# A change to a kernel

A Trainium2 kernel in raw Bass. Each change is traced through the code before it is run; then its result is given, and at the end why.

## The inputs

From the reference program:

~~~python
kernel_name = 'mk_sandwich_d1_jaxref_r4_d6cbc8'
~~~

The reference program's inputs, by name, type and shape:

~~~text
L0_attn_x: float32 [4, 1024, 256]
L0_attn_W_in: float32 [512, 256]
L0_attn_conv_w: float32 [256, 3]
L0_attn_W_x: float32 [96, 256]
L0_attn_W_dt: float32 [256, 64]
L0_attn_b_dt: float32 [256]
L0_attn_A_log: float32 [256, 16]
L0_attn_D_param: float32 [256]
L0_attn_W_C: float32 [256, 16]
L0_attn_W_out: float32 [256, 256]
L0_ffn_gate_w: float32 [8, 256]
L0_ffn_W1: float32 [8, 256, 1024]
L0_ffn_b1: float32 [8, 1024]
L0_ffn_W2: float32 [8, 1024, 256]
L0_ffn_b2: float32 [8, 256]
L0_ffn_sW1: float32 [256, 1024]
L0_ffn_sb1: float32 [1024]
L0_ffn_sW2: float32 [1024, 256]
L0_ffn_sb2: float32 [256]
~~~

## The kernel

This version passes the check below. Parts that the changes do not touch are left out, as marked.

~~~python
import itertools
from contextlib import ExitStack
import concourse.bass as bass
from concourse import mybir
T, D, F, E, NB, TB = 4096, 256, 1024, 8, 4, 1024
NC, TC = 8, 512
NTOK = T // 128
ROUND_END = [3, 5, 8]
NR = len(ROUND_END)
ROUND = [range(4 * a, 4 * b) for a, b in zip([0] + ROUND_END, ROUND_END)]
WIDE = max(map(len, ROUND))
TILES = [-(-(2 * TC * n - E * 255) // 256) for n in ROUND_END]
NT = TILES[-1]
NHALF = (2 * T - 256 * NT + E * 127) // 128
NHALF += NHALF % 2
NDUO = NHALF // 2
NUNIT = NT + NHALF
LROWS = E * (T // 128) + NHALF
MOST = max(NHALF, *(b - a for a, b in zip([0] + TILES, TILES)))
CI, CT, CO, CM8, CBASE, CFIRST, CIOTA, CMH, CEP = 0, 128, 256, 264, 272, 280, 288, 312, 316
CW = 317
AHEAD = 8
NA, NS = 9, 8
NY = 2
FIRST_POST, LAST_POST, FIRST_PREP, LAST_PREP = 0, 27, 0, 27
LATE = 5
NGEN, NALL = 5, 8
SBUF_END = 229376
def routed_order():
    order = [("t", m) for m in range(TILES[-2])]
    tiles, duos = [("t", m) for m in range(TILES[-2], NT)], [("d", m) for m in range(NDUO)]
    while tiles or duos:
        order += tiles[:1] + duos[:1]
        tiles, duos = tiles[1:], duos[1:]
    return order
ROUTED = routed_order()
def round_of(group):
    kind, m = group
    return NR - 1 if kind == "d" else next(r for r in range(NR) if m < TILES[r])
def units(group):
    kind, m = group
    return [m] if kind == "t" else [NT + 2 * m, NT + 2 * m + 1]
def columns(group):
    kind, m = group
    first = 2 * m if kind == "t" else 2 * NT + 2 * m
    return [first, first + 1]
SET = 3
SETS = [ROUTED[a:b] for a, b in zip([0] + TILES, TILES[:-1])]
SETS += [ROUTED[a:a + SET] for a in range(TILES[-2], len(ROUTED), SET)]
SET_OF = {group: n for n, groups in enumerate(SETS) for group in groups}
def timetable():
    rows, groups, agenda = [], [], []
    use, posted, open_uses = itertools.count(), set(), set()
    now, room_for, listed = [0], [NGEN], [0]
    def say(*row):
        rows.append(row)
        if row[0] in TAKING:
            open_uses.add(row[-1])
        elif row[0] in GIVING:
            open_uses.discard(used(row[0], row[1:]))
    def later(n, *row):
        agenda.append((now[0] + n, row))
    def tick():
        now[0] += 1
        due = [row for at, row in agenda if at <= now[0]]
        agenda[:] = [(at, row) for at, row in agenda if at > now[0]]
        for row in due:
            say(*row)
        fetch()
    def room():
        while len(open_uses) > room_for[0] - (2 if past[0] else 3):
            yield
    def normalised(kind, i, split):
        say("stats", kind, i)
        yield
        yield
        say("normal", kind, i, split)
        yield
        yield
    def crossed(step, i):
        g0, g1 = next(use), next(use)
        say(step, i, 0, g0)
        yield
        say(step, i, 1, g1)
        say(step + "_out", i, 0, g0)
        yield
        say(step + "_out", i, 1, g1)
        yield
# ... lines 89 to 164 left out
    def decay_until(m):
        while decayed[0] < min(m, 32 * NC):
            say("decay", *divmod(decayed[0], 32))
            decayed[0] += 1
    def main(i):
        if i == 0:
            say("spread", 0, 0)
        for k in range(32):
            m = 32 * i + k
            decay_until(m + AHEAD + 1 if k > LAST_PREP else min(m + AHEAD + 1, 32 * i + 32))
            if k % 2 == 0 and m + 2 < 32 * NC:
                say("spread", *divmod(m // 2 + 1, 16))
            if k % 2 == 0:
                say("mult", i, k // 2)
            say("scan", i, k)
            yield
# ... lines 181 to 281 left out
    def ready(n):
        if n < listed[0]:
            chunks = min(ROUND_END[round_of(ROUTED[n])], LATE)
            if any(("s", i, q) not in summed for i in range(chunks) for q in range(2)):
                return False
        return (n < listed[0] and all(now[0] >= ready_at.get(key, 1 << 30)
                                      for key in [("rows", n), ("w1", units(ROUTED[n])[0])]))
    def take(group):
        groups.append(group)
        return len(groups) - 1
    def up(n, direct):
        held = None
        for u in range(4):
# ... lines 295 to 306 left out
    def down(n, direct):
        yield from room()
        g = next(use)
        for p in range(4):
            say("down", n, p, g)
            yield
        if direct:
            say("down_out", n, g)
        else:
            later(3, "down_out", n, g)
        summed.add(groups[n])
        if groups[n][0] != "s":
            downed.update(units(groups[n]))
            later(2 if direct else 5, "scatter", n)
        elif groups[n][1] < LATE:
            later(2 if direct else 5, "store", n)
    def turn(s):
        yield from room()
        g = next(use)
        say("turn", s, g)
        yield
        if room_for[0] == NGEN:
            yield
        say("turn_out", s, g)
        turned[0] += 1
# ... lines 332 to 360 left out
    ended, past, summed = [False], [False], set()
    def direct():
        def pick():
            if waiting_s:
                group = waiting_s.pop(0)
            elif ready(taken[0]):
                group = ROUTED[taken[0]]
# ... lines 368 to 393 left out
    def part(side, n):
        for _ in range(n):
            next(side, None)
    def length(gen):
        n = sum(1 for _ in gen)
        rows.clear()
        posted.clear()
        open_uses.clear()
        waiting_s.clear()
        agenda.clear()
        return n
    n_prep, n_post = length(prep(1)), length(post(1))
    use = itertools.count()
    beside = pairs()
    routing = (step for r in range(NR) for step in route(r))
    for _ in prep(0):
# ... lines 410 to 414 left out
        for k, _ in enumerate(main(i)):
# ... lines 416 to 432 left out
    for _ in beside:
# ... lines 434 to 439 left out
    for n, _ in enumerate(last):
# ... lines 441 to 449 left out
    for n, _ in enumerate(beside):
# ... lines 451 to 461 left out
    for n, _ in enumerate(beside):
        tick()
        chunk, whole = divmod(done, 2)
# ... lines 465 to 467 left out
    for _ in final:
        pass
    return rows, groups
def finishing(say):
    for i in range(NC):
        say("stats", 4, i)
        yield
        if i:
            say("normal", 4, i - 1, False)
        if i:
            say("result", i - 1)
        yield
    say("normal", 4, NC - 1, True)
    say("result", NC - 1)
TAKING = {"xT", "nT", "xc", "z", "dbc", "dt", "cmat", "wout", "logit", "count", "turn", "up", "down"}
GIVING = {"xT_out", "nT_out", "xc_out", "z_out", "dbc_out", "dt_sum", "yadd", "gated", "lg_out",
          "place", "turn_out", "up_out", "down_out"}
TOP, WEIGH, PLACE = 14, 3, 7
CARRIES = 10
SELECTED = [19 * (r + 1) for r in range(NR)] + [19 * NR + 16]
def used(step, a):
    return a[2] if step == "up_out" else a[-1]
def taps(i, c):
    return 6 * i + 3 * c - 1 if i else c + 1
def emptied(step, a):
    i, n = (*a, 0, 0)[:2]
    if step in ("xT", "nT", "z"):
        return step + "_out", 2 * i + n + 1
    if step == "xc":
        return ("xc_out", taps(i, n)) if i else ("conv", 2 * n + 2)
    if step == "dbc":
        return ("bp_out", i + 1) if i else ("dbc_out", 1)
    if step == "dt":
        return "dt_done", 2 * i + n + 1
    if step == "cmat":
        return "yadd", 2 * i + n + 1
    if step == "wout":
        return "gated", 2 * i + n + 1
    if step == "logit":
        return "lg_out", i + 1
    if step == "count":
        return "place", PLACE * (i + 1)
    if step == "turn":
        return "turn_out", i + 1
    if step == "up":
        return "up_out", 4 * i + n + 1
    if step == "down" and n == 3:
        return "down_out", i + 1
def banks():
    where, turns, before, held, last, at, size = {}, {}, {}, set(), {}, -1, NGEN
    for step, *a in PLAN:
        if step == "widen":
            size = NALL
        elif step in TAKING and a[-1] not in where:
            g = a[-1]
            assert len(held) < size
            at = (at + 1) % size
            while at in held:
                at = (at + 1) % size
            held.add(at)
            if at in last:
                before[g], turns[g] = EMPTIED[last[at]], turns[last[at]] + 1
            else:
                before[g], turns[g] = ("scan", 32 * NC) if at >= NGEN else None, 1
            where[g], last[at] = at, g
        elif step in GIVING:
            held.discard(where[used(step, a)])
    return where, turns, before
PLAN, GROUPS = timetable()
EMPTIED = {row[-1]: e for row in PLAN if (e := emptied(row[0], row[1:]))}
BANK, TURN, BEFORE = banks()
NTH = {group: n for n, group in enumerate(GROUPS)}
DOWN = {row[1]: row[3] for row in PLAN if row[0] == "down"}
TURNED = {row[1]: row[2] for row in PLAN if row[0] == "turn"}
APART = sum(row[0] == "gelu" for row in PLAN)
assert all(row[1] < APART for row in PLAN if row[0] == "gelu")
SLOT = {(row[1], row[2]): row[3] for row in PLAN if row[0] == "fetch"}
FILLED = {}
for (w, unit), slot in SLOT.items():
    FILLED[w, unit] = 1 + sum(k[0] == w and SLOT[k] == slot for k in FILLED)
GROUP_OF = {unit: n for n, group in enumerate(GROUPS) if group[0] != "s" for unit in units(group)}
UNIT_ROUND = {unit: round_of(group) for group in ROUTED for unit in units(group)}
def stored():
    value, slot = {}, {(routed, k): 0 for routed in (False, True) for k in range(NY)}
    for n, group in enumerate(GROUPS):
        routed = group[0] != "s"
        slot[routed, n % NY] += 32 if routed else 16 if group[1] < LATE else 0
        value[n] = slot[routed, n % NY]
    return value, [slot[True, k] for k in range(NY)]
STORED, ALL_STORED = stored()
def act_tiles(split):
    return (0, 2) if split else range(4)
def build(nc, x, x_edge, W_inT, conv_w, W_xT, W_dtT, b_dt, A_log, D_param, W_CT, W_outT, gate_wT,
          W1, b1, W2, b2, sW1, sb1, sW2, sb2, cst, sel, vals, pads, out):
    f32, bf16, i32, u32 = mybir.dt.float32, mybir.dt.bfloat16, mybir.dt.int32, mybir.dt.uint32
    ALU, ACT, AX = mybir.AluOpType, mybir.ActivationFunctionType, mybir.AxisListType
    x1_d = nc.dram_tensor("x1_d", [T, D], f32, kind="Internal").ap()
    xn_d = nc.dram_tensor("xn_d", [T, D], f32, kind="Internal").ap()
    acc_d = nc.dram_tensor("acc_d", [T + 128, D], f32, kind="Internal").ap()
    list_d = nc.dram_tensor("list_d", [LROWS * 128, 3], f32, kind="Internal").ap()
    lists = list_d.rearrange("(r p) w -> p r w", p=128)
    with ExitStack() as ctx:
        at = [nc.sbuf_base + -nc.sbuf_base % 32]
        def put(name, shape, dt=f32):
            n = 2 if dt == bf16 else 4
            for s in shape[1:]:
                n *= s
            a = nc.alloc_sbuf_tensor_at(name, shape, dt, offset=at[0]).ap()
            at[0] += n + -n % 32
            return a
        def sem(name):
            return ctx.enter_context(nc.semaphore(name))
        def rows8(a):
            return a.rearrange("(j p) d -> p j d", p=128)
        C = put("C", [128, CW])
        SEL = put("SEL", [96, 16], bf16)
# ... lines 584 to 587 left out
        VAL = put("VAL", [128, 64, 3])
# ... lines 589 to 600 left out
        sb2t = put("sb2t", [128, D])
# ... lines 602 to 605 left out
        ID = put("ID", [128, 2 * NT + NHALF, 3])
        R = put("R", [128, 4 * 8 * WIDE])
        pr, oh1, oh2, eq = (R[:, 8 * WIDE * i:8 * WIDE * (i + 1)].rearrange("p (j e) -> p j e", e=8) for i in range(4))
        pos, ge = pr, R[:, 8 * WIDE:8 * WIDE + 8 * MOST].rearrange("p (k e) -> p k e", e=8)
        M = put("M", [128, WIDE + 1, 8])
# ... lines 611 to 617 left out
        scale = put("scale", [128, 3, 2, 2, 4])
# ... lines 619 to 627 left out
        G = [put(f"G{i}", [128, 2, 256]) for i in range(2)]
        XT = [put(f"XT{i}", [128, 2, 256]) for i in range(2)]
        bb1 = [put(f"bb1{i}", [128, 8]) for i in range(2)]
        bb2 = [put(f"bb2{i}", [128, D]) for i in range(2)]
        weights = at[0]
        w1 = [put(f"w1{i}", [128, 2, F]) for i in range(2)]
        w2 = [put(f"w2{i}", [128, 8, D]) for i in range(2)]
# ... lines 635 to 647 left out
        A = [put(f"A{i}", [128, 512]) for i in range(NA)]
        states = at[0]
        S0 = [[put(f"Ssum{i}{c}", [128, 512]) for c in range(2)] for i in range(2)]
        S = put("S", [128, NS, 512])
# ... lines 652 to 655 left out
        at[0] = weights
        hx, hxT = put("hx", [128, 256]), put("hxT", [128, 2, 8])
        at[0] = decays
        xa = [put(f"xa{i}", [128, 4, 256]) for i in range(1, 5)]
        assert at[0] <= states
        at[0] = states
        xa = [None] + xa + [put(f"xa{i}", [128, 4, 256]) for i in range(5, NC)]
        at[0] = kept
# ... lines 664 to 670 left out
        at[0] = weights
        ACC = [put(f"ACC{n}", [128, 2, 256]) for n in range(16)]
        assert at[0] <= kept
        PSUM = ctx.enter_context(nc.psum_tensor("psum", [128, 8 * 512], f32))
        PS = [PSUM[:, 512 * i:512 * i + 512] for i in range(8)]
        BB, UB = PS[0:2], PS[2]
        full = [sem(f"full{i}") for i in range(NALL)]
# ... lines 678 to 694 left out
        spread, decay, mult, scan, nsum = sem("spread"), sem("decay"), sem("mult"), sem("scan"), sem("nsum")
        carried = sem("carried")
        ymul, yadd, gated = sem("ymul"), sem("yadd"), sem("gated")
        x1p, x1v = sem("x1_by_pool"), sem("x1_by_dve")
        got_xr = [sem(f"got_xr{i}") for i in range(2)]
        st_x1, st_xn = sem("stored_x1"), sem("stored_xn")
        nT_out, lg_out = sem("nT_out"), sem("lg_out")
        up_out, gelu, down_out = sem("up_out"), sem("gelu"), sem("down_out")
        padded, got_val, acc_set, added = sem("padded"), sem("got_val"), sem("acc_set"), sem("bias_added")
        top, soft, weigh, place, select = (sem(n) for n in ("top2", "soft", "weigh", "place", "select"))
        tabled = [sem(f"tabled{i}") for i in range(NR)]
        got_id = [sem(f"got_id{i}") for i in range(len(SETS))]
        got_g = [sem(f"got_g{i}") for i in range(2)]
        got_w = {w: [sem(f"got_{w}{i}") for i in range(4)] for w in ("w1", "w2")}
        turn_out = sem("turn_out")
        st_y, st_sh = ([sem(f"stored_{k}{i}") for i in range(NY)] for k in "ys")
        got_l = [sem(f"got_l{i}") for i in range(NC)]
        got_acc = [sem(f"got_acc{i}") for i in range(NC)]
        resd = sem("result")
        st_out = [sem(f"stored_out{i}") for i in range(4)]
        emptying = {"xT_out": xT_out, "nT_out": nT_out, "xc_out": xc_out, "z_out": z_out,
                    "bp_out": bp_out, "conv": conv, "dbc_out": dbc_out, "dt_done": dt_done, "yadd": yadd, "gated": gated, "lg_out": lg_out,
                    "place": place, "turn_out": turn_out, "up_out": up_out, "down_out": down_out, "scan": scan}
        def bank(g):
            return PS[(3 + BANK[g]) % 8]
        def xrows(i):
            return x[i // 2][TC * (i % 2):TC * (i % 2) + TC, :]
        def act_normals(kind, i):
            return 4 * (i + 1) - (2 if i >= (0 if kind == 1 else NC - 1) else 0)
        def wait_stored(eng, n):
            if n >= 0:
                eng.wait_ge((st_sh if GROUPS[n][0] == "s" else st_y)[n % NY], STORED[n])
        def wait_ids(eng, group):
            n = SET_OF[group]
            eng.wait_ge(got_id[n], 16 * sum(len(units(g)) for g in SETS[n]))
        def wait_weights(eng, w, unit):
            eng.wait_ge(got_w[w][SLOT[w, unit]], 32 * FILLED[w, unit])
        def less_high(eng, i):
            eng.wait_ge(dbc_out, i + 1)
            eng.wait_ge(bp_out, i + 1)
            eng.wait_ge(xT_out, 2 * i + 2)
            eng.tensor_tensor(bp32, dbc[i % 2][0:64, :], bst[i % 2][0:64, :], ALU.subtract).then_inc(mid, 1)
        def less_mid(eng, i):
            eng.wait_ge(mid_out, i + 1)
            eng.tensor_tensor(bp32[0:32, :], bp32[0:32, :], bst[i % 2][0:32, :], ALU.subtract).then_inc(low, 1)
        def times_x(eng, i, c):
            eng.wait_ge(dt_done, 2 * i + c + 1)
            eng.wait_ge(xs_done, 2 * i + c + 1)
            if i >= 2:
                eng.wait_ge(mult, 32 * (i - 1))
            eng.tensor_tensor(us[i % 2][:, c, :], dts[i % 2][:, c, :], xs[i % 2][:, c, :], ALU.mult).then_inc(u_done, 1)
        block = ctx.enter_context(nc.Block())
        @block.tensor
        def _(eng):
            def take(g):
                if BEFORE[g] is not None:
                    name, value = BEFORE[g]
                    eng.wait_ge(emptying[name], value)
                return bank(g)
            for step, *a in PLAN:
                if step == "xT":
# ... lines 756 to 762 left out
                    for j in range(4):
                        t = eng.transpose(ps[:, 128 * j:128 * j + 128], xnb[:, j, 128 * c:128 * c + 128], ident)
                    t.then_inc(full[BANK[g]], 1)
                elif step == "xc":
                    i, c, g = a
# ... lines 768 to 776 left out
                    for k in range(2):
                        t = eng.matmul(ps, wxz[:, k, 128 * c:128 * c + 128], xnT[:, k, :], start=k == 0, stop=k == 1)
                    t.then_inc(full[BANK[g]], 1)
                    if i == 0 and c == 1:
                        eng.wait_ge(edge_tc, 1)
# ... lines 782 to 786 left out
                elif step == "z":
                    i, q, g = a
                    ps = take(g)
                    for j in range(2):
                        for k in range(2):
                            t = eng.matmul(ps[:, 256 * j:256 * j + 256],
                                           xnT[:, k, 128 * (2 * q + j):128 * (2 * q + j) + 128],
                                           wxz[:, k, 256:512], start=k == 0, stop=k == 1)
                    t.then_inc(full[BANK[g]], 1)
                elif step == "dbc":
                    i, g = a
# ... lines 798 to 801 left out
                    for k in range(2):
                        t = eng.matmul(ps, wx[:, k, :], xs[i % 2][:, k, :], start=k == 0, stop=k == 1)
                    t.then_inc(full[BANK[g]], 1)
                elif step == "dt":
                    i, c, g = a
# ... lines 807 to 881 left out
                elif step == "up":
# ... lines 883 to 905 left out
                    else:
# ... lines 907 to 912 left out
                        for f in range(4):
                            for k in range(2):
                                t = eng.matmul(ps[:, 128 * f:128 * f + 128],
                                               w1[SLOT["w1", unit]][:, k, 128 * (f0 + f):128 * (f0 + f) + 128],
                                               XT[at % 2][:, k, 128 * half:128 * half + 128], start=k == 0, stop=k == 1)
                    t.then_inc(full[BANK[g]], 1)
                elif step == "down":
                    n, part, g = a
                    kind, *what = GROUPS[n]
                    k = part // 2
                    if part == 0:
                        take(g)
                        if n < APART:
                            eng.wait_ge(gelu, n + 1)
                        else:
                            eng.wait_ge(up_out, 4 * n + 4)
                    w = s2
                    if kind != "s":
                        unit = units(GROUPS[n])[k if kind == "d" else 0]
                        w = w2[SLOT["w2", unit]]
                        if part == 0 or kind == "d" and part == 2:
                            wait_weights(eng, "w2", unit)
                    for f in range(4 * (part % 2), 4 * (part % 2) + 4):
                        t = eng.matmul(bank(g)[:, 256 * k:256 * k + 256], hT[n % 2][:, f, 128 * k:128 * k + 128],
                                       w[:, f, :], start=f == 0, stop=f == 7)
                    if part == 3:
                        t.then_inc(full[BANK[g]], 1)
        @block.vector
        def _(eng):
            def into(kind, i, j):
                if kind == 4:
                    return ACC[2 * i + j // 2][:, j % 2, :]
                return {1: xnb, 2: gb, 3: nb}[kind][:, j, :]
            def of(kind, i, j):
                if kind == 4:
                    return ACC[2 * i + j // 2][:, j % 2, :]
                return {1: xnb, 2: gb, 3: gb}[kind][:, j, :]
            def apply(kind, i):
                eng.wait_ge(nmd[kind], i + 1)
                for j in (1, 3):
                    eng.tensor_scalar(into(kind, i, j), of(kind, i, j), rs[kind][i % 2][:, j:j + 1],
                                      nm[kind][i % 2][:, j:j + 1], ALU.mult, ALU.add).then_inc(normv[kind], 1)
            read = None
            done = {}
            def one(s, i):
                i.then_inc(s, 1)
                done[s] = done.get(s, 0) + 1
                eng.wait_ge(s, done[s])
            def over_e(v, n=8):
                return v.unsqueeze(2).to_broadcast([128, n, 8])
            def over_j(v, n=8):
                return v.unsqueeze(1).to_broadcast([128, n, 8])
            def best(score, m, oh, w):
                one(top, eng.reduce_max(m[:, 0:w], score, axis=AX.X))
                one(top, eng.tensor_tensor(eq[:, 0:w, :], score, over_e(m[:, 0:w], w), ALU.is_equal))
                one(top, eng.tensor_tensor(eq[:, 0:w, :], eq[:, 0:w, :], over_j(iom8, w), ALU.mult))
                one(top, eng.tensor_reduce(ix[:, 0:w], eq[:, 0:w, :], axis=AX.X, op=ALU.min))
                one(top, eng.tensor_tensor(oh, over_e(ix[:, 0:w], w), over_j(iom8, w), ALU.is_equal))
            for step, *a in PLAN:
                if step == "stats":
                    kind, b = a
                    n = 4
                    for j in range(n):
# ... lines 976 to 982 left out
                            else:
                                eng.wait_ge(x1p, 2 * b + j // 2 + 1)
                        elif kind == 4 and j % 2 == 0:
                            if b < LATE:
                                eng.wait_ge(got_acc[b], 32)
                            else:
                                eng.wait_ge(down_out, NTH["s", b, j // 2] + 1)
                        if j == 0 and read:
                            eng.wait_ge(*read)
                        i = eng.bn_stats(stats[:, j, :], of(kind, b, j))
                    i.then_inc(statd[kind], 1)
                    eng.wait_ge(statd[kind], 2 * b + 1)
                    if b >= 2:
# ... lines 996 to 1046 left out
                elif step == "dbc_out":
                    i, g = a
                    if i == 0:
                        eng.wait_ge(full[BANK[g]], TURN[g])
                        eng.tensor_copy(dbc[0], bank(g)).then_inc(dbc_out, 1)
                elif step == "mid":
                    i, = a
# ... lines 1054 to 1059 left out
                elif step == "dt_out":
                    i, c, g = a
                    if i == 0:
                        eng.wait_ge(full[BANK[g]], TURN[g])
                        eng.tensor_scalar(dts[0][:, c, :], bank(g), bdt[:, c:c + 1], 0.0, ALU.add, ALU.max).then_inc(relu, 1)
                elif step == "u":
                    i, c = a
# ... lines 1067 to 1166 left out
                elif step == "place":
                    r, g = a
                    w, first = len(ROUND[r]), 2 * ROUND[r].start
                    p, o1, o2 = pos[:, 0:w, :], oh1[:, 0:w, :], oh2[:, 0:w, :]
                    eng.wait_ge(full[BANK[g]], TURN[g])
                    one(place, eng.tensor_tensor(p, over_j(filled, w),
                                                 bank(g)[:, 0:8 * w].rearrange("p (j e) -> p j e", e=8), ALU.add))
# ... lines 1174 to 1211 left out
                elif step == "turn_out":
                    n, g = a
                    eng.wait_ge(full[BANK[g]], TURN[g])
                    if n >= 2:
                        eng.wait_ge(up_out, 4 * NTH[ROUTED[n - 2]] + 4)
                    eng.tensor_copy(XT[n % 2].rearrange("p c t -> p (c t)"), bank(g)).then_inc(turn_out, 1)
                elif step == "down_out":
                    n, g = a
                    kind, *what = GROUPS[n]
                    eng.wait_ge(full[BANK[g]], TURN[g])
                    if n == 0:
                        eng.wait_ge(got_s, 64)
                    if kind == "s" and what[0] >= LATE:
                        i, q = what
                        eng.wait_ge(got_acc[i], 32)
                        to = ACC[2 * i + q]
                        eng.tensor_tensor(to.rearrange("p j d -> p (j d)"), to.rearrange("p j d -> p (j d)"), bank(g),
                                          ALU.add).then_inc(down_out, 1)
                    else:
                        wait_stored(eng, n - NY)
                        if kind != "s":
                            wait_ids(eng, GROUPS[n])
                        for k in range(2):
                            bias = sb2t
                            if kind != "s":
                                unit = units(GROUPS[n])[k if kind == "d" else 0]
                                wait_weights(eng, "w2", unit)
                                bias = bb2[SLOT["w2", unit]]
                            t = eng.tensor_tensor(y[n % NY][:, k, :], bias, bank(g)[:, 256 * k:256 * k + 256], ALU.add)
                            if kind != "s":
                                t.then_inc(added, 1)
                        if kind != "s":
                            at = ROUTED.index(GROUPS[n])
                            for k, col in enumerate(columns(GROUPS[n])):
                                eng.wait_ge(added, 2 * at + k + 1)
                                t = eng.tensor_scalar(y[n % NY][:, k, :], y[n % NY][:, k, :], ID[:, col, 2:3], None, ALU.mult)
                        t.then_inc(down_out, 1)
                elif step == "result":
                    i, = a
                    for q in range(2):
                        n = 2 * i + q
                        if i == NC - 1:
# ... lines 1254 to 1260 left out
        def _(eng):
            def exp_ln():
                eng.preload_act_table_set("natural_log_exp_and_others")
            def evacuate(g):
                eng.wait_ge(full[BANK[g]], TURN[g])
                return bank(g)
            exp_ln()
            eng.wait_ge(got_v, 96)
            eng.activation(nea, nea, ACT.Exp).then_inc(nea_exp, 1)
            for step, *a in PLAN:
                if step == "normal":
# ... lines 1272 to 1279 left out
                    for j in act_tiles(both):
# ... lines 1281 to 1285 left out
                        eng.activation(to, of, ACT.Identity, bias=nm[kind][n][:, j:j + 1],
                                       scale=rs[kind][n][:, j:j + 1]).then_inc(norma[kind], 1)
                elif step == "xT_out":
                    i, c, g = a
# ... lines 1290 to 1296 left out
                elif step == "xc_out":
# ... lines 1298 to 1303 left out
                    for k, to in [(1, xs[i % 2]), (0, us[i % 2]), (2, dts[i % 2])][:None if i else 1]:
                        eng.activation(to[:, c, :], ps, ACT.Identity, scale=cw[:, c, k:k + 1]).then_inc(xc_out, 1)
                elif step == "z_out":
                    i, q, g = a
# ... lines 1308 to 1311 left out
                elif step == "silu":
# ... lines 1313 to 1317 left out
                    for c in range(2):
                        e, t, k = (i - 1, 0, 0) if i % 2 else (i + 1, 511, 2)
                        eng.wait_ge(conv, 4 * i + 2 * c + 2)
                        eng.activation(xs[i % 2][:, c, t:t + 1], edge[:, c, e:e + 1], ACT.Identity,
                                       bias=xs[i % 2][:, c, t:t + 1], scale=cw[:, c, k:k + 1]).then_inc(edged, 1)
                        eng.wait_ge(edged, 2 * i + c + 1)
                        eng.activation(xs[i % 2][:, c, :], xs[i % 2][:, c, :], ACT.Silu).then_inc(xs_done, 1)
# ... lines 1325 to 1349 left out
                elif step == "dt_out":
# ... lines 1351 to 1354 left out
                    if i:
                        eng.activation(dts[i % 2][:, c, :], ps, ACT.Relu, bias=bdt[:, c:c + 1]).then_inc(dt_out, 1)
                        eng.wait_ge(dt_out, 4 * i + 2 * c - 1)
                    else:
                        eng.wait_ge(relu, c + 1)
                    eng.activation(ps, ps, ACT.Abs, bias=bdt[:, c:c + 1]).then_inc(dt_out, 1)
                elif step == "softplus":
                    i, *gs = a
                    for c in range(2):
                        eng.wait_ge(dt_out, 4 * i + 2 * c if i else c + 1)
                        eng.activation(bank(gs[c]), bank(gs[c]), ACT.Exp, scale=-1.0).then_inc(softp, 1)
                    for c in range(2):
                        eng.wait_ge(softp, 4 * i + c + 1)
                        eng.activation(bank(gs[c]), bank(gs[c]), ACT.Ln, bias=1.0).then_inc(softp, 1)
                elif step == "decay":
                    i, k = a
# ... lines 1371 to 1376 left out
                    if m >= NA:
                        eng.wait_ge(scan, m - NA + 1)
                    eng.activation(A[m % NA], dts[i % 2][:, c, :], ACT.Exp, scale=nea[:, c, n:n + 1]).then_inc(decay, 1)
                elif step == "nT_out":
                    i, c, g = a
                    ps = evacuate(g)
                    if i >= 3 and c == 0:
                        eng.wait_ge(up_out, 4 * NTH["s", i - 3, 1] + 4)
                        eng.wait_ge(lg_out, i - 2)
                    eng.copy(nT[i % 3][:, c, :], ps).then_inc(nT_out, 1)
# ... lines 1387 to 1395 left out
                elif step == "up_out":
# ... lines 1397 to 1400 left out
                    if n >= 2 and u == 0:
                        eng.wait_ge(full[BANK[DOWN[n - 2]]], TURN[DOWN[n - 2]])
                    if kind == "d":
                        k, f0 = u // 2, 4 * (u % 2)
# ... lines 1405 to 1409 left out
                    else:
                        bias = sb1t
                        if kind == "t":
                            wait_weights(eng, "w1", what[0])
                            bias = bb1[SLOT["w1", what[0]]]
                        elif n == 0 and u == 0:
                            eng.wait_ge(got_s, 64)
                        for f in range(2):
                            t = eng.activation(hT[n % 2][:, 2 * u + f, :], ps[:, 256 * f:256 * f + 256], fn,
                                               bias=bias[:, 2 * u + f:2 * u + f + 1])
                    t.then_inc(up_out, 1)
                elif step == "gelu":
                    n, last = a
                    eng.wait_ge(up_out, 4 * n + 4)
                    eng.activation(hT[n % 2], hT[n % 2], ACT.Gelu).then_inc(gelu, 1)
                    if last:
                        exp_ln()
        @block.gpsimd
        def _(eng):
            eng.wait_ge(got_c, 16)
            for step, *a in PLAN:
# ... lines 1431 to 1477 left out
                elif step == "scan":
                    i, k = a
                    n, c = k // 2, k % 2
                    s = 30 * i + k - 2
                    eng.wait_ge(scan, 32 * i + k + 1)
                    if i % 2 == 0 and n == 0:
                        eng.tensor_copy(carry[:, k:k + 1], S0[i % 2][c][:, 511:512]).then_inc(carried, 1)
# ... lines 1485 to 1505 left out
                elif step == "table":
                    r, n = a
                    if n == 0:
                        eng.wait_ge(place, PLACE * (r + 1))
                        if r == 0:
                            eng.wait_ge(padded, 16)
# ... lines 1512 to 1517 left out
                elif step == "gather":
                    n, = a
                    r = round_of(ROUTED[n])
                    wait_ids(eng, ROUTED[n])
                    eng.wait_ge(st_xn, 16 * ROUND_END[r])
                    if n >= 2:
                        eng.wait_ge(full[BANK[TURNED[n - 2]]], TURN[TURNED[n - 2]])
                    for k, col in enumerate(columns(ROUTED[n])):
                        eng.indirect_dma_start(
                            G[n % 2][:, k, :], None, xn_d[0:TC * ROUND_END[r], :],
                            bass.IndirectOffsetOnAxis(ap=ID[:, col, 0:1].bitcast(u32), axis=0),
                        ).then_inc(got_g[n % 2], 16)
                elif step == "scatter":
                    n, = a
                    eng.wait_ge(down_out, n + 1)
                    at, r = ROUTED.index(GROUPS[n]), round_of(GROUPS[n])
                    if at:
                        wait_stored(eng, NTH[ROUTED[at - 1]])
                    else:
                        eng.wait_ge(acc_set, 16)
                    if at == 0 or round_of(ROUTED[at - 1]) < r:
                        for i in range(min(ROUND_END[r], LATE)):
                            for q in range(2):
                                wait_stored(eng, NTH["s", i, q])
                    for k, col in enumerate(columns(GROUPS[n])):
                        if k and GROUPS[n][0] == "d":
                            eng.wait_ge(st_y[n % NY], STORED[n] - 16)
                        eng.indirect_dma_start(
                            acc_d, bass.IndirectOffsetOnAxis(ap=ID[:, col, 1:2].bitcast(u32), axis=0),
                            y[n % NY][:, k, :], None, compute_op=ALU.add).then_inc(st_y[n % NY], 16)
        @block.sync
        def _(eng):
            def load_x(i):
                if i:
                    eng.wait_ge(low_out, i)
                for q in range(2):
                    eng.dma_start(xnb[:, 2 * q:2 * q + 2, :], rows8(xrows(i))[:, 2 * q:2 * q + 2, :]).then_inc(got_x[q], 16)
# ... lines 1555 to 1572 left out
            eng.dma_start(sb1t, sb1).then_inc(got_s, 16)
            eng.dma_start(sb2t, sb2.unsqueeze(0).to_broadcast([128, D])).then_inc(got_s, 16)
            eng.dma_start(VAL, vals.rearrange("p (n w) -> p n w", w=3)).then_inc(got_val, 16)
            eng.dma_start(list_d, pads).then_inc(padded, 16)
# ... lines 1577 to 1581 left out
            for step, *a in PLAN:
# ... lines 1583 to 1601 left out
                    if i == NC - 1:
                        eng.wait_ge(normv[3], 2)
                    eng.dma_start(rows8(xn_d[TC * i:TC * (i + 1), :]), nb).then_inc(st_xn, 16)
                elif step == "store":
                    n, = a
                    _, i, q = GROUPS[n]
                    eng.wait_ge(down_out, n + 1)
                    eng.dma_start(rows8(acc_d[TC * i + 256 * q:TC * i + 256 * q + 256, :]), y[n % NY]).then_inc(st_sh[n % NY], 16)
                elif step == "ids":
                    n, = a
                    for unit in (u for group in SETS[n] for u in units(group)):
                        r = UNIT_ROUND[unit]
                        eng.wait_ge(select, SELECTED[NR if unit >= NT else r])
                        eng.wait_ge(tabled[r], 32 * len(ROUND[r]))
                        row = eng.value_load(trow[0:1, unit:unit + 1], min_val=0, max_val=LROWS - (2 if unit < NT else 1))
                        if unit < NT:
                            eng.dma_start(ID[:, 2 * unit:2 * unit + 2, :], lists[:, bass.ds(row, 2), :]).then_inc(got_id[n], 16)
                        else:
                            eng.dma_start(ID[:, NT + unit, :], lists[:, bass.ds(row, 1), :].squeeze(1)).then_inc(got_id[n], 16)
                elif step == "fetch":
                    w, unit, slot, before = a
                    if before is not None:
                        n = GROUP_OF[before]
                        if w == "w1":
                            eng.wait_ge(up_out, 4 * n + (4 if before == units(GROUPS[n])[-1] else 2))
                        else:
                            eng.wait_ge(down_out, n + 1)
                    elif slot >= 2:
                        eng.wait_ge(lg_out, NC)
                        eng.wait_ge(st_x1, 16 * NC)
                        eng.wait_ge(st_xn, 16 * NC)
                    eng.wait_ge(select, SELECTED[NR if unit >= NT else UNIT_ROUND[unit]])
                    e = eng.value_load(texp[0:1, unit:unit + 1], min_val=0, max_val=E - 1)
# ... lines 1635 to 1637 left out
                    else:
                        eng.dma_start(w2[slot], w2v[bass.ds(e, 1)].squeeze(0)).then_inc(got_w[w][slot], 16)
                        eng.dma_start(bb2[slot], b2[bass.ds(e, 1)].to_broadcast([128, D])).then_inc(got_w[w][slot], 16)
                elif step == "load_x1":
                    i, = a
# ... lines 1643 to 1648 left out
                elif step == "load_acc":
                    for k in range(NY):
                        eng.wait_ge(st_y[k], ALL_STORED[k])
                    for i in range(LATE):
                        for q in range(2):
                            wait_stored(eng, NTH["s", i, q])
                    for i in [0, *range(LATE, NC), *range(1, LATE)]:
                        for n in (2 * i, 2 * i + 1):
# ... lines 1657 to 1665 left out
def kernel(**inputs):
# ... lines 1667 to 1671 left out
    def a(name):
        return np.ascontiguousarray(inputs[name])
    def t(name):
        return np.ascontiguousarray(np.asarray(inputs[name]).T)
    def cols(name):
        return np.ascontiguousarray(np.asarray(inputs[name]).reshape(-1, 128).T)
# ... lines 1678 to 1712 left out
    aps = {n: nc.dram_tensor(n, v.shape, mb.dt.from_np(v.dtype), kind="ExternalInput").ap()
           for n, v in arrays.items()}
    out = nc.dram_tensor("out", (NB, TB, D), mb.dt.float32, kind="ExternalOutput").ap()
# ... lines 1716 to 1719 left out
~~~

## The check

Each version is built for the chip and then run in the instruction-level simulator with its race detector on. The run must end, and the outputs must be finite and agree with the reference within bounds. A version can fail by a data race, a semaphore race, a deadlock, NaN or inf, wrong values, a read of memory that it has not written, or a refusal by the build. The simulator fills memory that was never written with NaN and refuses most reads of bytes that still belong to an earlier tile.

## Change 1, to the kernel above

~~~diff
--- before.py
+++ after.py
@@ -310,14 +310,17 @@
         for p in range(4):
             say("down", n, p, g)
             yield
-        if direct:
+        if groups[n][0] != "s":
+            later(0 if direct else 3, "biased", n, g)
+            later(1 if direct else 4, "weighed", n, g)
+        elif direct:
             say("down_out", n, g)
         else:
             later(3, "down_out", n, g)
         summed.add(groups[n])
         if groups[n][0] != "s":
             downed.update(units(groups[n]))
-            later(2 if direct else 5, "scatter", n)
+            later(3 if direct else 6, "scatter", n)
         elif groups[n][1] < LATE:
             later(2 if direct else 5, "store", n)
     def turn(s):
@@ -481,7 +484,7 @@
     say("result", NC - 1)
 TAKING = {"xT", "nT", "xc", "z", "dbc", "dt", "cmat", "wout", "logit", "count", "turn", "up", "down"}
 GIVING = {"xT_out", "nT_out", "xc_out", "z_out", "dbc_out", "dt_sum", "yadd", "gated", "lg_out",
-          "place", "turn_out", "up_out", "down_out"}
+          "place", "turn_out", "up_out", "down_out", "weighed"}
 TOP, WEIGH, PLACE = 14, 3, 7
 CARRIES = 10
 SELECTED = [19 * (r + 1) for r in range(NR)] + [19 * NR + 16]
@@ -489,6 +492,10 @@
     return a[2] if step == "up_out" else a[-1]
 def taps(i, c):
     return 6 * i + 3 * c - 1 if i else c + 1
+def whole(n):
+    if GROUPS[n][0] == "s":
+        return "down_out", sum(group[0] == "s" for group in GROUPS[:n + 1])
+    return "weighed", ROUTED.index(GROUPS[n]) + 1
 def emptied(step, a):
     i, n = (*a, 0, 0)[:2]
     if step in ("xT", "nT", "z"):
@@ -512,7 +519,7 @@
     if step == "up":
         return "up_out", 4 * i + n + 1
     if step == "down" and n == 3:
-        return "down_out", i + 1
+        return whole(i)
 def banks():
     where, turns, before, held, last, at, size = {}, {}, {}, set(), {}, -1, NGEN
     for step, *a in PLAN:
@@ -699,7 +706,7 @@
         got_xr = [sem(f"got_xr{i}") for i in range(2)]
         st_x1, st_xn = sem("stored_x1"), sem("stored_xn")
         nT_out, lg_out = sem("nT_out"), sem("lg_out")
-        up_out, gelu, down_out = sem("up_out"), sem("gelu"), sem("down_out")
+        up_out, gelu, down_out, weighed = sem("up_out"), sem("gelu"), sem("down_out"), sem("weighed")
         padded, got_val, acc_set, added = sem("padded"), sem("got_val"), sem("acc_set"), sem("bias_added")
         top, soft, weigh, place, select = (sem(n) for n in ("top2", "soft", "weigh", "place", "select"))
         tabled = [sem(f"tabled{i}") for i in range(NR)]
@@ -714,7 +721,7 @@
         st_out = [sem(f"stored_out{i}") for i in range(4)]
         emptying = {"xT_out": xT_out, "nT_out": nT_out, "xc_out": xc_out, "z_out": z_out,
                     "bp_out": bp_out, "conv": conv, "dbc_out": dbc_out, "dt_done": dt_done, "yadd": yadd, "gated": gated, "lg_out": lg_out,
-                    "place": place, "turn_out": turn_out, "up_out": up_out, "down_out": down_out, "scan": scan}
+                    "place": place, "turn_out": turn_out, "up_out": up_out, "down_out": down_out, "weighed": weighed, "scan": scan}
         def bank(g):
             return PS[(3 + BANK[g]) % 8]
         def xrows(i):
@@ -724,6 +731,9 @@
         def wait_stored(eng, n):
             if n >= 0:
                 eng.wait_ge((st_sh if GROUPS[n][0] == "s" else st_y)[n % NY], STORED[n])
+        def wait_whole(eng, n):
+            name, value = whole(n)
+            eng.wait_ge(emptying[name], value)
         def wait_ids(eng, group):
             n = SET_OF[group]
             eng.wait_ge(got_id[n], 16 * sum(len(units(g)) for g in SETS[n]))
@@ -986,7 +996,7 @@
                             if b < LATE:
                                 eng.wait_ge(got_acc[b], 32)
                             else:
-                                eng.wait_ge(down_out, NTH["s", b, j // 2] + 1)
+                                wait_whole(eng, NTH["s", b, j // 2])
                         if j == 0 and read:
                             eng.wait_ge(*read)
                         i = eng.bn_stats(stats[:, j, :], of(kind, b, j))
@@ -1215,36 +1225,28 @@
                     if n >= 2:
                         eng.wait_ge(up_out, 4 * NTH[ROUTED[n - 2]] + 4)
                     eng.tensor_copy(XT[n % 2].rearrange("p c t -> p (c t)"), bank(g)).then_inc(turn_out, 1)
+                elif step == "biased":
+                    n, g = a
+                    eng.wait_ge(full[BANK[g]], TURN[g])
+                    for k in range(2):
+                        half, unit = bank(g)[:, 256 * k:256 * k + 256], units(GROUPS[n])[k if GROUPS[n][0] == "d" else 0]
+                        wait_weights(eng, "w2", unit)
+                        eng.tensor_tensor(half, bb2[SLOT["w2", unit]], half, ALU.add).then_inc(added, 1)
                 elif step == "down_out":
                     n, g = a
-                    kind, *what = GROUPS[n]
+                    _, i, q = GROUPS[n]
                     eng.wait_ge(full[BANK[g]], TURN[g])
                     if n == 0:
                         eng.wait_ge(got_s, 64)
-                    if kind == "s" and what[0] >= LATE:
-                        i, q = what
+                    if i >= LATE:
                         eng.wait_ge(got_acc[i], 32)
                         to = ACC[2 * i + q]
                         eng.tensor_tensor(to.rearrange("p j d -> p (j d)"), to.rearrange("p j d -> p (j d)"), bank(g),
                                           ALU.add).then_inc(down_out, 1)
                     else:
                         wait_stored(eng, n - NY)
-                        if kind != "s":
-                            wait_ids(eng, GROUPS[n])
                         for k in range(2):
-                            bias = sb2t
-                            if kind != "s":
-                                unit = units(GROUPS[n])[k if kind == "d" else 0]
-                                wait_weights(eng, "w2", unit)
-                                bias = bb2[SLOT["w2", unit]]
-                            t = eng.tensor_tensor(y[n % NY][:, k, :], bias, bank(g)[:, 256 * k:256 * k + 256], ALU.add)
-                            if kind != "s":
-                                t.then_inc(added, 1)
-                        if kind != "s":
-                            at = ROUTED.index(GROUPS[n])
-                            for k, col in enumerate(columns(GROUPS[n])):
-                                eng.wait_ge(added, 2 * at + k + 1)
-                                t = eng.tensor_scalar(y[n % NY][:, k, :], y[n % NY][:, k, :], ID[:, col, 2:3], None, ALU.mult)
+                            t = eng.tensor_tensor(y[n % NY][:, k, :], sb2t, bank(g)[:, 256 * k:256 * k + 256], ALU.add)
                         t.then_inc(down_out, 1)
                 elif step == "result":
                     i, = a
@@ -1418,6 +1420,16 @@
                             t = eng.activation(hT[n % 2][:, 2 * u + f, :], ps[:, 256 * f:256 * f + 256], fn,
                                                bias=bias[:, 2 * u + f:2 * u + f + 1])
                     t.then_inc(up_out, 1)
+                elif step == "weighed":
+                    n, g = a
+                    at = ROUTED.index(GROUPS[n])
+                    wait_stored(eng, n - NY)
+                    wait_ids(eng, GROUPS[n])
+                    eng.wait_ge(added, 2 * at + 2)
+                    for k, col in enumerate(columns(GROUPS[n])):
+                        t = eng.activation(y[n % NY][:, k, :], bank(g)[:, 256 * k:256 * k + 256], ACT.Identity,
+                                           scale=ID[:, col, 2:3])
+                    t.then_inc(weighed, 1)
                 elif step == "gelu":
                     n, last = a
                     eng.wait_ge(up_out, 4 * n + 4)
@@ -1529,7 +1541,7 @@
                         ).then_inc(got_g[n % 2], 16)
                 elif step == "scatter":
                     n, = a
-                    eng.wait_ge(down_out, n + 1)
+                    wait_whole(eng, n)
                     at, r = ROUTED.index(GROUPS[n]), round_of(GROUPS[n])
                     if at:
                         wait_stored(eng, NTH[ROUTED[at - 1]])
@@ -1605,7 +1617,7 @@
                 elif step == "store":
                     n, = a
                     _, i, q = GROUPS[n]
-                    eng.wait_ge(down_out, n + 1)
+                    wait_whole(eng, n)
                     eng.dma_start(rows8(acc_d[TC * i + 256 * q:TC * i + 256 * q + 256, :]), y[n % NY]).then_inc(st_sh[n % NY], 16)
                 elif step == "ids":
                     n, = a
@@ -1625,7 +1637,7 @@
                         if w == "w1":
                             eng.wait_ge(up_out, 4 * n + (4 if before == units(GROUPS[n])[-1] else 2))
                         else:
-                            eng.wait_ge(down_out, n + 1)
+                            wait_whole(eng, n)
                     elif slot >= 2:
                         eng.wait_ge(lg_out, NC)
                         eng.wait_ge(st_x1, 16 * NC)
~~~

### Trace

1. Hunks, in order.
- `down` in the timetable: routed groups now say `biased` at +0/+3 and `weighed` at +1/+4. `scatter` moves to +3/+6. Shared groups keep `down_out`.
- `GIVING` gains `weighed`, which frees the bank.
- New `whole(n)` gives (`down_out`, number of "s" groups so far) or (`weighed`, ROUTED index + 1). `emptied("down")` uses it.
- New semaphore `weighed`, its entry in `emptying`, and the helper `wait_whole`.
- `stats` kind 4, `scatter`, `store` and `fetch` w2 now wait through `wait_whole`.
- DVE `biased`: bank += bb2 in place, `added` +1 per half. DVE `down_out` handles shared groups only.
- ACT `weighed`: y = bank * ID weight, `weighed` +1.

2. Sizes. `TILES` is [5, 13, 25]: (3072-2040)/256 rounds up to 5, (5120-2040)/256 to 13, (8192-2040)/256 to 25. NHALF is 2808//128 = 21, made even: 22. NDUO is 11, so there are 36 routed groups. `weighed` ends at 36 and `added` at 72. There are 16 shared groups, so `down_out` ends at 16. No SBUF is added. One semaphore is added; the printed lists come to somewhat over a hundred, against the 256 the Trainium skill gives in its overview.

3. Names at build. `EMPTIED` is computed after `PLAN, GROUPS = timetable()`, so `whole` finds both. In `emptied`, a `down` row (n, 3, g) binds i = n and n = 3, so `whole(i)` receives the group number. The local `chunk, whole = divmod(done, 2)` sits inside `timetable`, which does not call the global. ACT's `at` is local to its own function. `used("weighed", (n, g))` is a[-1] = g. These close.

4. Do the counts follow the order of increments? Routed groups are taken as `ROUTED[taken[0]]`, so the k-th routed down is ROUTED[k-1]. ROUTED[0] gives `added` 1, 2 and `weighed` 1. ROUTED[17] waits `added` >= 36 and gives 18. ROUTED[35] waits 72 and gives 36. Each semaphore has one incrementing engine: DVE for `added` and `down_out`, ACT for `weighed`. The old `added` waits already needed this order. For shared groups, the count in `GROUPS[:n + 1]` equals the number of DVE `down_out` instructions issued so far. No other engine can fill these counts.

5. In direct mode, does `later(0)` with `later(1)` misplace rows? At time t the agenda holds (t, biased), (t+1, weighed), (t+3, scatter). The next tick makes now = t+1 and both first rows are due, in agenda order. `fetch()` runs after them in the same tick, so a w2 fetch waiting for this group still follows `weighed`. In the other mode a fetch row may precede `weighed`, as it could precede `down_out`. SP then waits for ACT, and ACT waits for ids, for `added` and for the store of n-2. One way for that to close a cycle is the SP store of a shared group n-2 lying behind the fetch. That store comes at +5 after down(n-2), and another group's ups and downs lie between. The pace of `pairs` and `fetch` is left out, but these distances are unaltered for shared stores.

6. Can a bank held one tick longer break `assert len(held) < size`? With NGEN = 5, `room` passes only when at most 2 uses are open, so the side stream alone reaches at most 3. `crossed` opens two at once, making 5. The side stream's bound depends on `room`, and not on how long each use is held. A longer hold makes `room` yield more often; the agenda empties on ticks. Takes in omitted lines of `pairs`, `prep`, `post` and `up` cannot be counted.

7. PSUM accesses of a routed bank. PE writes it and raises `full` on part 3. DVE waits `full[BANK[g]] >= TURN[g]`, then updates both halves. ACT waits `eng.wait_ge(added, 2 * at + 2)`, so both DVE instructions have finished before ACT reads. PE's next `take` waits (`weighed`, at + 1) through `BEFORE`. That increment is on the second activation, and the Trainium skill's PSUM page calls the ScalarE queue strict FIFO. FIFO issue alone is not completion of the first activation. The passing code uses the same form at `up_out`: two activations, one increment on the last. That form does not prove it, but the PSUM page says engine-attached updates fire on completion, and both activations run down one in-order ACT pipeline, the second after the first. No bank is shared by two engines at one moment.

8. Operand rules. `biased` has one PSUM input (`half`) and one SBUF input (bb2), fp32 output, the output exactly over its input: element for element, with no shifted overlap. The 4-byte PSUM write rule holds. `weighed` reads fp32 PSUM with a [128,1] fp32 scale and default bias, as `xc_out` does. The Trainium skill's ScalarE page lists identity-like cheap functions as present in every set, so the table state does not matter. DVE writes do not touch the written-bits, and the next group in the bank begins with `start` matmuls that overwrite.

9. Who writes y, and in what order? Group n routed, n-2 routed: ACT waits st_y for n-2, whose scatter read y. Group n routed, n-2 shared and early: ACT waits st_sh; that store waited `down_out`, so DVE's write is covered as well. Group n shared, n-2 routed: DVE waits st_y, whose scatter waited `weighed`. If n-2 were a late shared group, `STORED` would not cover n-4. Late groups wait `got_acc`, which follows `load_acc` and all of st_y, so a routed group behind one would already have hung. For n = 0 and 1, `wait_stored` is empty and y is fresh.

10. Other reads. ID is awaited by `wait_ids` on ACT. DVE dropped that wait together with its ID reads. bb2 is read only in `biased` after `wait_weights`; its refill waits `weighed`, which implies `added`. `sb2t` is read after got_s when n == 0, on the same engine as before. The scatter reads y after `weighed`, and the store after `down_out`.

11. Does ACT now block on something behind it? `weighed(n)` needs scatter(n-2) on Pool, which needs `weighed(n-2)`, earlier on ACT. `biased(n)` needs only PE and weights. At the end, late DVE `down_out` waits `got_acc`, hence the last scatter, hence the last `weighed` and `biased`. Those rows are emitted one tick after the last routed down, while a late group still needs up and down steps, so the last `biased` precedes it on DVE. Could the +3 scatter be lost at the end of the agenda? Six late groups remain to tick through. The position of `load_acc` is in omitted lines; it blocks SP only, and the scatter is on Pool.

12. Leftover waits on `down_out` with old values? `stats`, `scatter`, `store`, `fetch` and `emptied` all went over. An old value n + 1 above 16 in an omitted line would hang; none is visible.

13. Values: (psum + b2) * weight is unchanged algebra, in fp32. The riskiest new access is ACT's read of the bank just rewritten by DVE, closed by `eng.wait_ge(added, 2 * at + 2)`. The remaining doubt is the omitted scheduling code. The forecast is a pass.

Verdict before the run: it passes the check (chance of passing: 84 in 100).

### Result

The version passed the check. It also gave the right result on a Trainium2 chip.

## Why change 1 passed

A near version failed with a data race:

~~~text
PsumBankConflict: PSUM bank conflict (core 0): Activation READ(psum) and the earlier DVE WRITE(psum) both use PSUM bank 6, partitions 0-31, and nothing orders them: the earlier instruction is DVE instruction #738 and engine Activation is only synchronized with DVE instructions through #737.
Prior Instruction I-5647 : DVE TensorTensor wait:S[got_w20]>=32 out=[dt.float32@psum_set+3328:[[4096, 128], [1, 256]]] in=[dt.float32@bb20_112_set:[[256, 128], [1, 256]], dt.float32@psum_set+3328:[[4096, 128], [1, 256]]] op=AluOpType.add  update:S[bias_added]++1
[cut]
~~~

From that version to this one:

~~~diff
--- before.py
+++ after.py
@@ -1426,6 +1426,6 @@
                     wait_stored(eng, n - NY)
                     wait_ids(eng, GROUPS[n])
+                    eng.wait_ge(added, 2 * at + 2)
                     for k, col in enumerate(columns(GROUPS[n])):
-                        eng.wait_ge(added, 2 * at + k + 1)
                         t = eng.activation(y[n % NY][:, k, :], bank(g)[:, 256 * k:256 * k + 256], ACT.Identity,
                                            scale=ID[:, col, 2:3])
~~~

The riskiest place is the bank that two engines now use in turn. DVE `biased` adds `bb2` in place to both 256-column halves, then ACT `weighed` reads both. The two halves are 1 KiB each of one 2 KiB bank. The protecting line is `eng.wait_ge(added, 2 * at + 2)`, placed before the loop: ACT touches the bank only after both DVE adds have completed.

The near version waited inside the loop with `2 * at + k + 1`. For k = 0 that is satisfied by the first add, so ACT may read half 0 while DVE still writes half 1. The message names this pair. The DVE output starts at element 3328 = 6 * 512 + 256, the second half of bank 6, and ACT is synchronised only through #737, one instruction short of #738. The bytes are disjoint, but the bank and partitions are the same.

The rule comes from the message, and the Trainium skill's PSUM page agrees: guard by bank and quadrant, not by address; ScalarE against VectorE collides even on disjoint columns.

Reuse of the bank is closed by `return whole(i)`, which makes PE wait for `weighed`. Reuse of `y` is closed by `wait_stored(eng, n - NY)` on ACT and the scatter's `wait_whole(eng, n)`.

The trace in hindsight. The forecast was right. Step 7 decided it, with `2 * at + 2` read as covering both halves; step 13 names the same line. Recounted and correct: 36 routed groups, `added` 72, 16 shared, six late groups.

Step 2 is false in "the printed lists come to somewhat over a hundred": the printed semaphore lists come to 86, or 87 with `weighed`, and lines 678 to 694, which hold more, are left out; the build's passing settles the limit.

In step 6, "`room` passes only when at most 2 uses are open" rests on the limit `room_for[0] - (2 if past[0] else 3)`, which with NGEN = 5 is 2 as long as `past[0]` is not set. The build's passing settles the assertion for this plan.

Step 6 and the fetch pace in step 5 rested on left-out lines; step 7's completion of the first activation is an inference from FIFO order. The pass settles the fetch cycle and any stale `down_out` count in this plan.

To carry over. When a change makes one engine rewrite a PSUM bank in place and another read it, check that the reader's first wait covers the writer's last access to the whole bank, not only the half being read.
